# A change to a kernel

A Trainium2 kernel in raw Bass. Each change is traced through the code before it is run; then its result is given, and at the end why.

## The inputs

The reference program's inputs, by name, type and shape:

~~~text
x: float32 [64, 256, 256]
ctx_1024: float32 [64, 77, 256]
L0_xattn_wq: float32 [256, 1024]
L0_xattn_wk: float32 [256, 1024]
L0_xattn_wv: float32 [256, 1024]
L0_xattn_wo: float32 [1024, 256]
L0_xattn_norm_w: float32 [256]
L1_xattn_mq_w: float32 [16, 256, 16]
L1_xattn_mq_b: float32 [16, 16]
L1_xattn_mk_w: float32 [16, 256, 16]
L1_xattn_mk_b: float32 [16, 16]
L1_xattn_mv_w: float32 [16, 256, 16]
L1_xattn_mv_b: float32 [16, 16]
L1_xattn_m_proj_w: float32 [256, 256]
L1_xattn_m_proj_b: float32 [256]
L1_xattn_cq_w: float32 [16, 256, 16]
L1_xattn_cq_b: float32 [16, 16]
L1_xattn_ck_w: float32 [16, 256, 16]
L1_xattn_ck_b: float32 [16, 16]
L1_xattn_cv_w: float32 [16, 256, 16]
L1_xattn_cv_b: float32 [16, 16]
L1_xattn_c_proj_w: float32 [256, 256]
L1_xattn_c_proj_b: float32 [256]
L1_xattn_f_w1: float32 [256, 1024]
L1_xattn_f_b1: float32 [1024]
L1_xattn_f_w2: float32 [1024, 256]
L1_xattn_f_b2: float32 [256]
L1_xattn_ln1_g: float32 [256]
L1_xattn_ln1_b: float32 [256]
L1_xattn_ln2_g: float32 [256]
L1_xattn_ln2_b: float32 [256]
L1_xattn_ln3_g: float32 [256]
L1_xattn_ln3_b: float32 [256]
~~~

## The kernel

This version passes the check below. Parts that the changes do not touch are left out, as marked.

~~~python
from contextlib import ExitStack
import concourse.bass as bass
from concourse import mybir
ALU = mybir.AluOpType
ACT = mybir.ActivationFunctionType
AX_X = mybir.AxisListType.X
AX_XY = mybir.AxisListType.XY
F32 = mybir.dt.float32
F32R = mybir.dt.float32r
BF16 = mybir.dt.bfloat16
P = 128
EPS_RMS = 1e-6
# ... lines 13 to 15 left out
MASKED = -1e30
RINGS = {"bank": 8, "split": 1, "chain": 1, "max": 1, "summed": 1}
FIRST = 24
USES = {
# ... lines 20 to 217 left out
def steps(text):
    order, stages, banks = [], {}, {}
    for word in text.split():
        word, _, taken = word.partition(":")
        step = step_of(word.rstrip("+-"))
# ... lines 223 to 226 left out
def parts_of(text):
    items = []
    for word in text.split():
        word, _, part = word.partition("/")
# ... lines 231 to 237 left out
def tagged(text):
    for word in text.split():
        word, _, taken = word.partition(":")
        word, _, part = word.partition("/")
        name, _, tag = word.partition("@")
# ... lines 243 to 312 left out
def signals(plan):
    given = {r: [] for r in RINGS}
    for key in plan.pe:
        taken = plan.banks[key]
# ... lines 317 to 320 left out
    for step, part, tag in plan.dve:
        uses, key = USES[step[0]], (step, tag)
# ... lines 323 to 332 left out
        for _, _, s in given:
            uses[r][s] += 1
    return uses
class View:
    def __init__(self, of, past):
        self.of, self.past, self.seen = of, past, set()
    def next(self, step):
        self.seen.add(step)
        return self.of[step]
    def source(self, step):
# ... lines 343 to 348 stand in the diff
        opens, closes = opening_steps(plan), closing_steps(plan)
        of = {key: {"place": k, "opens": opens.get(key), "closes": closes.get(key), **{r: [None] * n for r, n in USES[key[0][0]].items()}}
              for k, key in enumerate(plan.steps)}
        for ring, given in signals(plan).items():
            at = [0] * RINGS[ring]
            for key, j, s in given:
                at[s] += 1
                value, total = before[ring][s] + at[s], sum(before[ring]) + sum(at)
                if per_turn is not None:
# ... lines 358 to 363 stand in the diff
            self.views[tag] = View({step: u for (step, t), u in of.items() if t == tag}, older)
    def entry(self, step, tag):
        view = self.views[tag]
        return self.batch[tag], view.next(step), step[0], view
    def pe_steps(self):
        for step, tag in self.plan.pe:
            yield (step, *self.entry(step, tag))
    def act_items(self):
        for step, part, tag in self.plan.act:
            yield (step, part, *self.entry(step, tag))
    def dve_items(self):
        for step, part, tag in self.plan.dve:
# ... lines 376 to 379 left out
def wait(eng, sem, value):
    if not (isinstance(value, int) and value < 1):
        eng.wait_ge(sem, value)
def decoder(nc, x, ctx, w, out):
    NB, T, C = x.shape
    S = ctx.shape[1]
    H = 16
    KT = C // P
    TT = T // P
# ... lines 389 to 399 left out
    with ExitStack() as stack:
        def sb(name, shape, dt=F32):
            return stack.enter_context(nc.sbuf_tensor(name, shape, dt))
        def sem(name):
            return stack.enter_context(nc.semaphore(name))
# ... lines 405 to 408 left out
        def split_pair(names, place):
            for n in names:
                rows, cols = w[n].shape
                wh[n] = place("hi_" + n, [P, rows // P, cols], F32R)
                wl[n] = place("lo_" + n, [P, rows // P, cols], F32R)
        split_pair(split_names, sb)
        keys_of = nc.dram_tensor("keys_of", [M0, P, NB * S], F32, kind="Internal").ap()
        values_of = nc.dram_tensor("values_of", [NB * S, H * D0], F32, kind="Internal").ap()
        cross_keys = nc.dram_tensor("cross_keys", [KT, 2, P, NB * S], F32, kind="Internal").ap()
# ... lines 418 to 424 stand in the diff
        bias_h, minus_bias = sb("bias_h", [P, MF]), sb("minus_bias", [P, MF])
        qbias = sb("qbias", [P, 2, KT])
        kbias = sb("kbias", [P, 2, KT, 2])
        row = sb("row", [P, 3, C])
        head_of32 = sb("head_of32", [P, H], F32R)
        xin = sb("xin", [P, TT, C])
        stats = sb("stats", [P, 3, TT, 6])
        mv = sb("mv", [P, 3, TT, 2])
        q0T = sb("q0T", [P, M0, T])
        k0bd = sb("k0bd", [P, M0, 2, S])
        kcbd = sb("kcbd", [P, KT, 2, S])
        vc = sb("vc", [P, H // 2, 3 * D1])
        x1 = sb("x1", [P, TT, C])
        xr = sb("xr", [P, TT, C])
# ... lines 439 to 453 stand in the diff
        with ExitStack() as early:
            def early_sb(name, shape, dt=F32):
                return early.enter_context(nc.sbuf_tensor(name, shape, dt))
            split_pair(early_names, early_sb)
            cin = early_sb("cin", [P, WINDOWS, C])
            ctT = [(early_sb(f"cTh{i}", [P, KT, GROUP * S], F32R), early_sb(f"cTl{i}", [P, KT, GROUP * S], F32R))
# ... lines 460 to 463 left out
            vcring = early_sb("vcring", [P, VCRING, H // 2, 3 * D1])
        split_pair(late_names, sb)
        xTh, xTl = sb("xTh", [P, KT, T], F32R), sb("xTl", [P, KT, T], F32R)
        v0 = sb("v0", [P, H * D0])
# ... lines 468 to 476 stand in the diff
        def flat(tile):
            return tile[:].rearrange("p k q -> p (k q)")
        full = [sem(f"full{i}") for i in range(RINGS["bank"])]
        free = [sem(f"free{i}") for i in range(RINGS["bank"])]
        maxed = sem("maxed")
        hi_done = sem("hi_done")
        logged, m_ready = [sem(f"logged{i}") for i in range(3)], [sem(f"m_ready{i}") for i in range(3)]
        aggregating = sem("aggregating")
        chain = sem("chain")
        x_in, xres_in, c_in = sem("x_in"), sem("xres_in"), sem("c_in")
        x_used, x1_used = sem("x_used"), sem("x1_used")
        batch_in, batch_read = ({n: sem(n + what) for n in BATCH} for what in ("_in", "_read"))
        stored = {n: [sem(f"{n}_stored{i}") for i in range(places)]
                  for n, places in (("k0", KRING), ("kc", KCRING), ("v0", VRING), ("vc", VCRING))}
        stat_ready = [sem(f"stat_ready{i}") for i in range(3)]
        rstd_ready = [sem(f"rstd_ready{i}") for i in range(3)]
        norm_ready = [sem(f"norm_ready{i}") for i in range(3)]
        x1_ready, xr_ready = sem("x1_ready"), sem("xr_ready")
        y_ready, y_stored = sem("y_ready"), sem("y_stored")
        summed_up, rows_in = sem("summed_up"), sem("rows_in")
        w_in = [sem(f"w_in{i}") for i in range(14)]
        w_hi, w_lo = sem("w_hi"), sem("w_lo")
        hidden_spread, value_spread, rows_made = sem("hidden_spread"), sem("value_spread"), sem("rows_made")
        consts_in, consts_made, tables_made = sem("consts_in"), sem("consts_made"), sem("tables_made")
        setup_step = sem("setup_step")
        def bank(s):
            return ps[:, s, :]
        x_v = x.rearrange("b (t p) c -> b p t c", p=P)
        out_v = out.rearrange("b (t p) c -> b p t c", p=P)
# ... lines 506 to 514 stand in the diff
                                                    and WEIGHTS[x[0][1]][2] is None)}
        LO_COUNT = {step[1]: k + 1 for k, step in enumerate(x[0] for x in HEAD.dve if x[0][0] == "w")}
        BIAS = {"mq": 0, "mk": 1, "mv": 2, "cq": 3}
        def staged(i):
            rows, cols = w[WEIGHTS[i][0]].shape
            return WEIGHTS[i][3][:, 0:rows // P * cols].rearrange("p (k n) -> p k n", n=cols)
# ... lines 521 to 530 left out
            run(Counts(TAIL, behind, (NB - 3, NB - 2, NB - 1), past=Counts(LOOP, last_turn, None), past_tags={0: 0, 1: 2}))
        def probs_slot(step, r):
            n = step[0]
            if n == "tr0":
# ... lines 535 to 543 stand in the diff
            if step == ("turn", 0):
                return xTh[:], xTl[:], KT, T
# ... lines 546 to 552 stand in the diff
            return zTh[:, :, ts], zTl[:, :, ts], KT, P
        def tokens(w):
            return min(P, GROUP * S - w * P)
        def windows(j):
# ... lines 557 to 574 left out
        def _(sp):
# ... lines 576 to 581 left out
            def context_windows(g):
# ... lines 583 to 586 left out
                sp.dma_start(cin[0:GROUP * S - full_rows, WINDOWS - 1, :], rows[full_rows:]).then_inc(c_in, 16)
            def load_batch(name, b):
# ... lines 589 to 596 left out
                elif name == "v0":
                    sp.dma_start(v0[0:S, :], batch_at(values_b, b, "a s n -> (a s) n")).then_inc(ready, 16)
# ... lines 599 to 615 left out
            sp.dma_start(row[:, :, :], w["rows"].unsqueeze(0).to_broadcast([P, 3, C])).then_inc(rows_in, 16)
            def run(part):
                for step, b, u, n, c in part.pe_steps():
# ... lines 619 to 639 left out
                    if u["closes"] and more:
                        s, v, _ = u["bank"][-1]
                        sp.wait_ge(full[s], v)
                        sp.sem_inc(batch_read[u["closes"]], 1)
                        load_batch(u["closes"], b + 1)
            def early_step(step, u, n):
                s, v, _ = u["bank"][0]
                if n == "b":
                    after = {"f1": ("wo0", "f1"), "mq": ("cp", "mq")}.get(WEIGHTS[step[1]][0])
                    if after:
                        sp.wait_ge(free[s], v)
                        split_over(after[1])
                        load(after[0])
                elif n == "ct":
                    if step[2] == (WINDOWS - 1) // 2 and step[1] + 1 < GROUPS:
                        sp.wait_ge(full[s], v)
                        context_windows(step[1] + 1)
                elif n == "ka":
                    g, hf, m = step[1:]
                    sp.wait_ge(free[s], v)
# ... lines 660 to 669 left out
                elif n == "va":
                    g, wi, h = step[1:]
                    sp.wait_ge(free[s], v)
# ... lines 673 to 682 left out
                    return tensor[b]
                return tensor[bass.ds(b, 1)].rearrange("a p t c -> (a p) t c")
            orders(sp, run)
            sp.wait_ge(y_stored, 16 * NB + 16)
# ... lines 687 to 693 stand in the diff
            nc.gpsimd.memset(k0bd[:], 0.0).then_inc(consts_made, 1)
# ... lines 695 to 701 stand in the diff
            def inverse_root(stage, ready, ts):
                pool.wait_ge(stat_ready[stage], ready)
                nc.gpsimd.tensor_tensor(rstd[:, stage, ts], veps[:, stage, ts], minus_half[:, ts],
                                        ALU.pow).then_inc(rstd_ready[stage], 1)
            def run(part):
                for step, b, u, n, c in part.pe_steps():
                    if n == "rms":
                        inverse_root(0, b + 1, slice(0, TT))
# ... lines 710 to 712 left out
                    elif n == "norm" and step[1] > 1:
# ... lines 714 to 717 left out
                        nc.gpsimd.tensor_tensor(xr[:, t, :], xs[:, t, :], row[:, k - 1, :], ALU.add).then_inc(xr_ready, 1)
                    elif n == "norm" and step[1] == 1:
# ... lines 720 to 723 left out
                        nc.gpsimd.tensor_tensor(x1[:, t, :], x1[:, t, :], row[:, 0, :], ALU.add).then_inc(x1_ready, 1)
            orders(pool, run)
        @block.scalar
        def _(act):
            def copy(o, i):
                return nc.scalar.copy(o, i)
            def landed(u, j=0):
                s, v, _ = u["bank"][j]
                act.wait_ge(full[s], v)
                return s
            def value_columns(dst, src, s):
                for e in range(2):
                    ins = copy(dst[:, :, 2 * D1 * e:2 * D1 * e + D1],
                               src.rearrange("p (g e d) -> p e g d", e=2, d=D1)[:, e])
                ins.then_inc(free[s], 1)
            def exponential_sums(u, j, w, heads, width, signal=None):
                (s, _, _), (_, _, total) = u["bank"][j], u["max"][j]
# ... lines 741 to 757 stand in the diff
                k = key_count(step) if step[0] == "ka" else value_count(step)
                if k >= places:
                    act.wait_ge(stored[name][k % places], 16 * (k // places))
                return k % places
            def pair_keys(dst, s, width, which):
                for m in range(KT):
                    for e in range(2):
                        ins = nc.scalar.activation(dst[:, m, e, :], bank(s)[:, m * width:(m + 1) * width], ACT.Identity,
                                                   bias=kbias[:, which, m, e:e + 1], scale=parity[:, e:e + 1])
                ins.then_inc(free[s], 1)
            def run(part):
                for step, r, b, u, n, c in part.act_items():
                    if n in ("turn", "pv", "pv0"):
                        hi, _, rows, cols = split_tile(step)
# ... lines 772 to 774 left out
                        copy(hi, bank(s)[:, 0:rows * cols].rearrange("p (a b) -> p a b", b=cols)).then_inc(hi_done, 1)
                    elif n == "q0":
                        s = landed(u)
                        copy(q0T[:, 2 * step[1]:2 * step[1] + 2, :],
                             bank(s).rearrange("p (a b) -> p a b", b=T)).then_inc(free[s], 1)
# ... lines 780 to 787 left out
                    elif n == "ka":
                        s, m = landed(u), step[3]
                        place = ring_free(step)
                        if m < M0:
                            copy(kring[:, place, :], bank(s)[:, 0:HALF]).then_inc(free[s], 1)
                            continue
                        act.wait_ge(tables_made, 1)
                        for e in range(2):
                            ins = nc.scalar.activation(kcring[:, place, e, :], bank(s)[:, 0:HALF], ACT.Identity,
                                                       bias=kbias[:, 1, m - M0, e:e + 1], scale=parity[:, e:e + 1])
                        ins.then_inc(free[s], 1)
                    elif n == "va":
                        s, t, h = landed(u), tokens(step[2]), step[3]
                        place = ring_free(step)
                        if h < 2:
                            copy(vring[0:t, place, :], bank(s)[0:t, :]).then_inc(free[s], 1)
                        else:
                            value_columns(vcring[0:t, place, :, :], bank(s)[0:t, 0:C], s)
                    elif n == "v1":
                        s = landed(u)
                        value_columns(v1[:, :, :, :].rearrange("p t g d -> p (t g) d"), bank(s), s)
# ... lines 809 to 825 stand in the diff
                        copy(dst[:, :, :, t * P:(t + 1) * P],
                             bank(s)[0:S, :].rearrange("p (a e q) -> p a e q", a=2, e=2)).then_inc(free[s], 1)
                    elif n == "sk2":
                        s = landed(u, r)
                        nc.scalar.activation(probs_slot(step, r)[0:S], bank(s)[0:S, :], ACT.Exp).then_inc(free[s], 1)
                    elif n in ("skA", "skB"):
                        s = landed(u, r)
                        nc.scalar.activation(probs_slot(step, r), bank(s), ACT.Exp).then_inc(free[s], 1)
                    elif n == "w":
# ... lines 835 to 837 left out
                        src = staged(i)
                        for k in pieces(i):
                            if g is None:
                                ins = nc.scalar.copy(wh[name][:, k, :], src[:, k, :])
                            else:
                                ins = nc.scalar.activation(wh[name][:, k, :], src[:, k, :], ACT.Copy,
                                                           scale=gain[:, g, k.start:k.stop])
                        ins.then_inc(w_hi, 1)
                    elif n == "q1":
                        s = landed(u)
# ... lines 848 to 854 stand in the diff
                        if isinstance(b, int) and b == 0:
                            act.wait_ge(tables_made, 2)
                        pair_keys(k1bd, landed(u), T, 0)
                if part.settle:
                    for s, v in part.taken_by(CARRIED_SUMS):
                        act.wait_ge(free[s], v)
            act.wait_ge(consts_in, 16 * 4)
            act.wait_ge(consts_made, 9)
# ... lines 863 to 865 left out
        def _(dve):
# ... lines 867 to 871 left out
            def small_tables():
# ... lines 873 to 879 left out
                dve.sem_inc(tables_made, 1)
# ... lines 881 to 884 left out
            def shifted_tables():
# ... lines 886 to 888 left out
                dve.sem_inc(tables_made, 1)
            def split_low(i):
                n, g, _, _ = WEIGHTS[i]
                src = staged(i)
                dve.wait_ge(w_hi, HI_COUNT[i])
                for k in pieces(i):
                    scale = 1.0 if g is None else gain[:, g, k.start:k.stop]
# ... lines 896 to 898 left out
            def add_product(u, i):
                n, _, shifted, _ = WEIGHTS[i]
                (s, v, _), = u["bank"]
                dve.wait_ge(full[s], v)
                if shifted is None:
# ... lines 904 to 906 left out
                    dve.sem_inc(free[s], 1)
                    dve.sem_inc(rows_made, 1)
# ... lines 909 to 911 left out
                dve.sem_inc(free[s], 1)
                if n == "f1":
# ... lines 914 to 916 left out
                    dve.sem_inc(hidden_spread, 1)
                if n == "mv":
# ... lines 919 to 922 left out
                    dve.sem_inc(value_spread, 1)
            for bank_free in free:
                dve.sem_inc(bank_free, FIRST)
            dve.wait_ge(consts_in, 16 * 4)
            dve.wait_ge(consts_made, 9)
            def link(u, j, ins):
                _, v, _ = u["chain"][j]
                ins.then_inc(chain, 1)
                dve.wait_ge(chain, v)
            def statistics(u, src, stage, eps, tiles=range(TT)):
# ... lines 933 to 935 left out
                dve.sem_inc(aggregating, 1)
# ... lines 937 to 948 left out
            def normalise(src, stage, value, dst, tiles=range(TT)):
                dve.wait_ge(rstd_ready[stage], value)
                for t in tiles:
                    if stage == 0:
                        ins = nc.vector.tensor_scalar(dst[:, t, :], src[:, t, :], rstd[:, 0, t:t + 1], None, ALU.mult)
                    else:
                        ins = nc.vector.tensor_scalar(dst[:, t, :], src[:, t, :], mv[:, stage, t, 0:1],
                                                      rstd[:, stage, t:t + 1], ALU.subtract, ALU.mult)
                ins.then_inc(norm_ready[stage], 1)
            def low_part(u, j, hi, lo, a, b, rows=P):
                (s, _, _), (_, _, n) = u["bank"][j], u["split"][j]
                dve.wait_ge(hi_done, n)
                src = bank(s)[0:rows, 0:a * b].rearrange("p (a b) -> p a b", b=b)
                nc.vector.tensor_tensor(lo, src, hi, ALU.subtract).then_inc(free[s], 1)
            def maxima(u, j, dst, heads, width):
                s, v, _ = u["bank"][j]
# ... lines 965 to 970 stand in the diff
                if k >= places:
                    dve.wait_ge(stored[name][k % places], 16 * (k // places))
                return k % places
            def run(part):
                for step, r, b, u, n, c in part.dve_items():
# ... lines 976 to 981 left out
                    elif n == "ct":
# ... lines 983 to 990 left out
                        ins.then_inc(free[s], 1)
                    elif n == "ka":
                        m = step[3]
                        (s, v, _), = u["bank"]
                        dve.wait_ge(full[s], v)
                        place = ring_free(step)
                        if m < M0:
                            nc.vector.tensor_copy(kring[:, place, :], bank(s)[:, 0:HALF]).then_inc(free[s], 1)
# ... lines 999 to 1002 left out
                        ins.then_inc(free[s], 1)
                    elif n == "va":
                        t, h = tokens(step[2]), step[3]
                        (s, v, _), = u["bank"]
                        dve.wait_ge(full[s], v)
                        place = ring_free(step)
                        nc.vector.tensor_copy(vring[0:t, place, :], bank(s)[0:t, :]).then_inc(free[s], 1)
# ... lines 1010 to 1012 left out
                    elif n == "stat":
                        k, t = step[1:]
                        (s, v, _), = c.of[("wo", t) if k == 1 else ("proj", k - 1, t)]["bank"]
                        dve.wait_ge(free[s], v)
# ... lines 1017 to 1024 left out
                    elif n in ("turn", "pv", "pv0"):
                        hi, lo, rows, cols = split_tile(step)
                        if step == ("turn", 0):
                            dve.wait_ge(hi_done, u["split"][0][2])
                            dve.sem_inc(x_used, 1)
                        low_part(u, 0, hi.bitcast(F32), lo, rows, cols)
                    elif n == "qs0":
                        t, g = step[1:]
                        hs = slice(4 * g, 4 * g + 4)
                        if r == 0:
                            maxima(u, 0, negmax[0][:, t, hs], 4, S)
                            continue
                        s = u["bank"][0][0]
                        dve.wait_ge(summed_up, u["summed"][0][2])
                        link(u, 0, nc.vector.reciprocal(over[:, t, hs], sums[0][:, t, hs]))
                        nc.vector.tensor_tensor(rows_of_four(t, g).rearrange("p (h k) -> p h k", h=4),
                                                bank(s)[:, 0:4 * S].rearrange("p (h k) -> p h k", h=4),
# ... lines 1042 to 1057 stand in the diff
                    elif n == "wo":
                        (s, v, _), = u["bank"]
                        t = step[1]
                        dve.wait_ge(full[s], v)
                        dve.wait_ge(xres_in, b * 16 + 16)
                        nc.vector.tensor_tensor(x1[:, t, :], bank(s)[:, 0:C], x1[:, t, :],
                                                ALU.add).then_inc(free[s], 1)
                    elif n == "proj":
                        k, t = step[1:]
                        (s, v, _), = u["bank"]
                        dve.wait_ge(full[s], v)
# ... lines 1069 to 1074 left out
                        nc.vector.tensor_tensor(xs[:, t, :], bank(s)[:, 0:C], (x1 if k == 1 else xr)[:, t, :],
                                                ALU.add).then_inc(free[s], 1)
                        if k == 1 and ("proj", 1, 1 - t) in c.seen:
                            for tile in range(TT):
                                (s, v, _), = c.of[("proj", 1, tile)]["bank"]
                                dve.wait_ge(free[s], v)
                            dve.sem_inc(x1_used, 1)
                    elif n == "h":
                        (s, v, _), = u["bank"]
                        dve.wait_ge(full[s], v)
# ... lines 1085 to 1098 left out
                        ins.then_inc(free[s], 1)
                    elif n == "f2":
                        (s, v, _), = u["bank"]
                        t = step[1]
                        dve.wait_ge(full[s], v)
                        dve.wait_ge(xr_ready, b * 4 + 3 + t)
                        nc.vector.tensor_tensor(y[:, t, :], bank(s)[:, 0:C], xr[:, t, :],
                                                ALU.add).then_inc(y_ready, 1)
                        dve.wait_ge(y_ready, b * 2 + t + 1)
                        dve.sem_inc(free[s], 1)
            dve.sem_inc(y_stored, 16)
            orders(dve, run)
        @block.tensor
        def _(pe):
            for bank_full in full:
                pe.sem_inc(bank_full, FIRST)
            pe.wait_ge(consts_made, 9)
            for _ in range(10):
                pe.wait_ge(consts_made, 9)
            def take_bank(u, j=0):
                s, v, _ = u["bank"][j]
# ... lines 1120 to 1133 stand in the diff
                s = take_bank(u)
                n, _, shifted, _ = WEIGHTS[i]
                src = staged(i)
                pe.wait_ge(w_in[i], 16)
                if shifted is not None:
                    pe.wait_ge(consts_in, 16 * 4)
                    for m in range(src.shape[2] // P):
                        for k in range(KT):
                            ins = pe.matmul(bank(s)[:, m:m + 1], src[:, k, m * P:(m + 1) * P], shift[:, shifted, k:k + 1],
                                            start=(k == 0), stop=(k == KT - 1))
                else:
                    e = ("mp", "cp", "f2").index(n)
                    pe.wait_ge(hidden_spread if n == "f2" else value_spread, 1)
# ... lines 1147 to 1149 left out
                ins.then_inc(full[s], 1)
# ... lines 1151 to 1161 left out
            def columns_product(u, name, m0, th, tl):
# ... lines 1163 to 1168 left out
                ins.then_inc(full[s], 1)
            def rows_product(u, name, tiles, th, tl):
                s = take_bank(u)
                for i, t in enumerate(tiles):
                    ts = slice(t * P, (t + 1) * P)
                    for k in range(KT):
                        ins = three(bank(s)[:, i * C:(i + 1) * C], th[:, k, ts], tl[:, k, ts],
                                    wh[name][:, k, :], wl[name][:, k, :], k == 0, k == KT - 1)
                ins.then_inc(full[s], 1)
            def tail_product(u, name, th, tl, t):
# ... lines 1179 to 1183 left out
                ins.then_inc(full[s], 1)
            def run(part):
                for step, b, u, n, c in part.pe_steps():
# ... lines 1187 to 1190 left out
                    elif n == "turn":
# ... lines 1192 to 1196 left out
                        else:
                            t = step[2]
                            place, count = norm_place(g, b, t)
                            pe.wait_ge(norm_ready[place], count)
                            ins = turn_tiles(s, z1 if g == 1 else z, range(t, t + 1))
                        ins.then_inc(full[s], 1)
                    elif n == "ct":
# ... lines 1204 to 1212 left out
                        ins.then_inc(full[s], 1)
                    elif n == "ka":
# ... lines 1215 to 1224 left out
                        ins.then_inc(full[s], 1)
                    elif n == "va":
                        g, wi, h = step[1:]
                        name, cols = ("wv0", slice(512 * h, 512 * h + 512)) if h < 2 else ("cv", slice(0, C))
# ... lines 1229 to 1236 left out
                        ins.then_inc(full[s], 1)
# ... lines 1238 to 1242 left out
                    elif n == "qs0":
# ... lines 1244 to 1246 left out
                        for j in range(2):
                            m = 2 * g + j
                            ins = pe.matmul(bank(s)[:, j * 2 * S:(j + 1) * 2 * S], q0T[:, m, t * P:(t + 1) * P],
                                            k0bd[:, m, :, :], start=True, stop=True)
                        ins.then_inc(full[s], 1)
                    elif n == "qs2":
                        t = step[1]
                        landed(c, u, step)
                        for m in range(KT):
# ... lines 1256 to 1262 stand in the diff
                    elif n in ("qsA", "qsB"):
                        landed(c, u, step)
                        for m in range(KT) if n == "qsA" else step[1:2]:
                            for r in range(4):
# ... lines 1267 to 1282 stand in the diff
                        for t in range(TT):
                            ins = pe.transpose(bank(s)[:, t * P:(t + 1) * P], mparts[:, t, :, :, :]
                                               .rearrange("p g a h -> p (g a h)").bitcast(F32), ident[:])
                        ins.then_inc(full[s], 1)
                    elif n == "tr0":
# ... lines 1288 to 1290 left out
                        for j in range(4):
                            ins = pe.transpose(bank(s)[0:S, j * P:(j + 1) * P], rows_of_four(t, g)[:, j * S:(j + 1) * S],
                                               ident[:])
                        ins.then_inc(full[s], 1)
                    elif n == "sk2":
                        m = step[1]
                        landed(c, u, step)
                        for e in range(2):
                            for r in range(4):
# ... lines 1300 to 1310 stand in the diff
                    elif n in ("skA", "skB"):
                        landed(c, u, step)
                        ks, qs, ms = (slice(0, P), slice(0, T), step[1:2]) if n == "skA" else (slice(P, T), slice(P, T), range(KT))
                        heads = [(m, e) for m in ms for e in range(2)]
                        cols = 512 // len(heads)
# ... lines 1316 to 1333 stand in the diff
                    elif n == "pv0":
                        i = step[1]
                        s = take_bank(u)
                        landed(c, u, step)
                        for j in range(2):
                            for e in range(2):
                                h = 4 * i + 2 * j + e
                                ins = pe.matmul(bank(s)[D0 * e:D0 * e + D0, j * T:(j + 1) * T], v0[0:S, D0 * h:D0 * h + D0],
                                                probs_slot(("tr0", 0, i), e)[0:S, j * T:(j + 1) * T], start=True, stop=True)
                        ins.then_inc(full[s], 1)
                    elif n == "pv":
# ... lines 1345 to 1347 left out
                        for e in range(2):
                            for r in range(4):
# ... lines 1350 to 1357 left out
                                ins = pe.matmul(bank(s)[rows, 0:T], lhs, p, start=(e == 0), stop=(k == 2 and e == 1),
                                                skip_group_check=True)
# ... lines 1360 to 1366 left out
                        ins.then_inc(full[s], 1)
# ... lines 1368 to 1372 left out
                    elif n == "q1":
                        landed(c, u, step)
                        if step[1] == 1:
                            columns_product(u, "mq", 0, z1Th, z1Tl)
                        else:
                            columns_product(u, "cq", 0, zTh, zTl)
# ... lines 1379 to 1381 left out
                    elif n == "v1":
                        landed(c, u, step)
                        rows_product(u, "mv", range(TT), z1Th, z1Tl)
# ... lines 1385 to 1391 stand in the diff
                    elif n == "f2":
                        landed(c, u, step)
                        tail_product(u, "f2", hTh, hTl, step[1])
                if part.settle:
                    for s, v in part.taken_by([step for step, _ in CARRIED]):
                        pe.wait_ge(free[s], v)
            orders(pe, run)
def kernel(**inputs):
# ... lines 1400 to 1403 left out
    heads = lambda a: np.ascontiguousarray(a.transpose(1, 0, 2).reshape(a.shape[1], -1))
    cols = lambda *vs: np.ascontiguousarray(
# ... lines 1406 to 1427 left out
~~~

## The check

Each version is built for the chip and then run in the instruction-level simulator with its race detector on. The run must end, and the outputs must be finite and agree with the reference within bounds. A version can fail by a data race, a semaphore race, a deadlock, NaN or inf, wrong values, a read of memory that it has not written, or a refusal by the build. The simulator fills memory that was never written with NaN and refuses most reads of bytes that still belong to an earlier tile.

## Change 1, to the kernel above

~~~diff
--- before.py
+++ after.py
@@ -343,6 +343,21 @@
         if step in self.of:
             return self.of[step]
         return self.past.of.get(step) if self.past else None
+FREED_BY_DVE = ("turn", "pv", "pv0", "ct", "qs0", "wo", "proj", "f2", "h")
+def freeing_places(plan):
+    places = {}
+    for engine, items in (("act", plan.act), ("dve", plan.dve)):
+        for k, (step, part, tag) in enumerate(items):
+            if (step[0] in FREED_BY_DVE) == (engine == "dve"):
+                places[(step, tag), 0 if engine == "dve" or part == "" else part] = (engine, k)
+    return places
+def latest(found):
+    last = {}
+    for current, u in found:
+        for (s, v, _), (engine, k) in zip(u["bank"], u["freed"]):
+            if engine not in last or (current, k) > last[engine][0]:
+                last[engine] = ((current, k), s, v)
+    return [(s, v) for _, s, v in last.values()]
 class Counts:
     def __init__(self, plan, before, batch, per_turn=None, turn=0, past=None, past_tags=None, settle=False):
         self.plan, self.batch, self.settle = plan, batch, settle
@@ -358,6 +373,10 @@
                     value = turn * per_turn[ring][s] + value
                     total = turn * sum(per_turn[ring]) + total
                 of[key][ring][j] = (s, value, total)
+        places = freeing_places(plan)
+        for key, u in of.items():
+            if "bank" in u:
+                u["freed"] = [places.get((key, j)) for j in range(len(u["bank"]))]
         self.views = {}
         for tag in {key[1] for key in plan.steps}:
             older = past.views[past_tags[tag]] if past and tag in past_tags else None
@@ -418,7 +437,8 @@
         cross_values = nc.dram_tensor("cross_values", [NB * S, H // 2 * 3 * D1], F32, kind="Internal").ap()
         ident = sb("ident", [P, P])
         identb = sb("identb", [P, P], BF16)
-        causal = sb("causal", [P, P], BF16)
+        before = sb("before", [P, T], BF16)
+        causal = before[:, T - P:T]
         small = sb("small", [P, 18])
         parity, minus_half, msq = small[:, 0:2], small[:, 2:4], small[:, 4:6]
         veps, rstd = (small[:, a:a + 6].rearrange("p (s t) -> p s t", t=TT) for a in (6, 12))
@@ -439,15 +459,14 @@
         xs = sb("xs", [P, TT, C])
         z = sb("z", [P, TT, C])
         z1 = sb("z1", [P, TT, C])
-        q1T = sb("q1T", [P, KT, T])
+        q1T = [sb("q1T0", [P, KT, T])]
         k1bd = sb("k1bd", [P, KT, 2, T])
         v1 = sb("v1", [P, TT, H // 2, 3 * D1])
         y = xr
-        negmax = [sb(f"negmax{i}", [P, TT, H]) for i in range(2)]
-        sums = [sb(f"sums{i}", [P, TT, H]) for i in range(2)]
-        logs = sb("logs", [P, TT, H])
+        negmax = [sb(f"negmax{i}", [P, TT, H]) for i in range(3)]
+        sums = [sb(f"sums{i}", [P, TT, H]) for i in range(3)]
+        logs = [sb(f"logs{i}", [P, TT, H]) for i in range(2)]
         mparts = sb("mparts", [P, TT, 4, 2, H], F32R)
-        maxT = sb("maxT", [P, T], F32R)
         over = sb("over", [P, TT, H])
         probs0 = sb("probs0", [P, 4, 512])
         probs1 = sb("probs1", [P, 8, 512])
@@ -468,9 +487,12 @@
         coTh, coTl = sb("coTh", [P, M0, T], F32R), sb("coTl", [P, M0, T], F32R)
         zTh, zTl = sb("zTh", [P, KT, T], F32R), sb("zTl", [P, KT, T], F32R)
         z1Th, z1Tl = sb("z1Th", [P, KT, T], F32R), sb("z1Tl", [P, KT, T], F32R)
-        rows0 = sb("rows0", [P, 2, 4 * S])
+        q1T += [sb("q1T1", [P, KT, T])]
+        maxT = [sb(f"maxT{i}", [P, T], F32R) for i in range(2)]
+        aTh, aTl = sb("aTh", [P, KT, T], F32R), sb("aTl", [P, KT, T], F32R)
+        rows0 = [sb(f"rows0_{i}", [P, 2, 4 * S]) for i in range(TT)]
         hTh, hTl = coTh, coTl
-        tables = logs[:, :, :].rearrange("p t h -> p (t h)")
+        tables = logs[1][:, :, :].rearrange("p t h -> p (t h)")
         gain = tables[:, 0:4 * KT].rearrange("p (g k) -> p g k", k=KT)
         shift = tables[:, 4 * KT:7 * KT].rearrange("p (g k) -> p g k", k=KT)
         bias = tables[:, 7 * KT:13 * KT].rearrange("p (g k) -> p g k", k=KT)
@@ -506,9 +528,9 @@
         half = [probs1[:, 4 * i:4 * i + 4, :].rearrange("p a b -> p (a b)") for i in range(2)]
         pair = [k1bd[:, m].rearrange("p a b -> p (a b)") for m in range(2)]
         WEIGHTS = [("wk0", None, None, flat(q0T)), ("ck", None, None, pair[0]), ("wv0", None, None, flat(probs0)),
-                   ("cv", None, None, pair[1]), ("wq0", 0, None, half[0]), ("f1", 3, 2, half[1]), ("mq", 1, 0, flat(q1T)),
+                   ("cv", None, None, pair[1]), ("wq0", 0, None, half[0]), ("f1", 3, 2, half[1]), ("mq", 1, 0, flat(q1T[0])),
                    ("mk", 1, 0, flat(z1)), ("mv", 1, 0, flat(x1)), ("mp", None, None, pair[0]), ("cq", 2, 1, pair[1]),
-                   ("cp", None, None, flat(q1T)), ("f2", None, None, half[0]), ("wo0", None, None, half[1])]
+                   ("cp", None, None, flat(q1T[0])), ("f2", None, None, half[0]), ("wo0", None, None, half[1])]
         NUMBER = {n: i for i, (n, _, _, _) in enumerate(WEIGHTS)}
         HI_COUNT = {step[1]: k + 1 for k, step in enumerate(x[0] for x in HEAD.act if x[0][0] == "w")}
         ROW_COUNT = {n: k + 1 for k, n in enumerate(WEIGHTS[x[0][1]][0] for x in HEAD.dve if x[0][0] == "b"
@@ -535,9 +557,7 @@
                 return probs0[:, 2 * r + step[2] % 2, :]
             return probs1[:, (4 if n == "skB" or n == "sk2" and step[1] == 0 else 0) + r, :]
         def rows_of_four(t, g):
-            if t == 0:
-                return rows0[:, g % 2, :]
-            return q0T[:, 2 * g:2 * g + 2, :].rearrange("p a q -> p (a q)")[:, 0:4 * S]
+            return rows0[t][:, g % 2, :]
         def norm_place(k, b, t):
             return (2, b * 2 + t + 1) if k == 1 else (1, b * 4 + 2 * k - 4 + t + 1)
         def split_tile(step):
@@ -546,7 +566,7 @@
             if step[0] == "pv0":
                 return coTh[:, 2 * step[1]:2 * step[1] + 2, :], coTl[:, 2 * step[1]:2 * step[1] + 2, :], 2, T
             if step[0] == "pv":
-                return zTh[:, step[2]:step[2] + 1, :], zTl[:, step[2]:step[2] + 1, :], 1, T
+                return aTh[:, step[2]:step[2] + 1, :], aTl[:, step[2]:step[2] + 1, :], 1, T
             ts = slice(step[2] * P, step[2] * P + P)
             if step[1] == 1:
                 return z1Th[:, :, ts], z1Tl[:, :, ts], KT, P
@@ -687,7 +707,7 @@
         @block.gpsimd
         def _(pool):
             nc.gpsimd.memset(ident[:], 0.0).then_inc(consts_made, 1)
-            nc.gpsimd.memset(causal[:], 0.0).then_inc(consts_made, 1)
+            nc.gpsimd.memset(before[:], 0.0).then_inc(consts_made, 1)
             nc.gpsimd.memset(minus_half[:], -0.5).then_inc(consts_made, 1)
             nc.gpsimd.memset(vcring[:], 0.0).then_inc(consts_made, 1)
             nc.gpsimd.memset(v1[:], 0.0).then_inc(consts_made, 1)
@@ -695,7 +715,7 @@
             pool.wait_ge(consts_made, 6)
             nc.gpsimd.affine_select(out=ident[:], in_=ident[:], compare_op=ALU.not_equal, fill=1.0, base=0,
                                     pattern=[[-1, P]], channel_multiplier=1).then_inc(consts_made, 1)
-            nc.gpsimd.affine_select(out=causal[:], in_=causal[:], compare_op=ALU.is_ge, fill=MASKED, base=0,
+            nc.gpsimd.affine_select(out=causal, in_=causal, compare_op=ALU.is_ge, fill=MASKED, base=0,
                                     pattern=[[-1, P]], channel_multiplier=1).then_inc(consts_made, 1)
             pool.wait_ge(consts_made, 8)
             nc.gpsimd.tensor_copy(identb[:], ident[:]).then_inc(consts_made, 1)
@@ -741,17 +761,12 @@
                 act.wait_ge(maxed, total)
                 for i, (t, h) in enumerate(heads):
                     scores = bank(s)[:, i * width:(i + 1) * width]
-                    ins = nc.scalar.activation(scores, scores, ACT.Exp, bias=negmax[w][:, t, h:h + 1],
+                    ins = nc.scalar.activation(scores, scores, ACT.Exp, bias=negmax[w][:, t, h:h + 1], scale=-1.0 if w == 1 else 1.0,
                                                accum_out=sums[w][:, t, h:h + 1])
                 ins.then_inc(signal or free[s], 1)
             def summed(c, reader):
                 found = [(st in c.of, c.source(st)) for st in LOOP_ORDER if st[0] in SUMMED[reader[1]]]
-                taken = [u for _, u in sorted((x for x in found if x[1]), key=lambda x: (x[0], x[1]["place"]))]
-                last = {}
-                for of in taken:
-                    for s, v, _ in of["bank"]:
-                        last[s] = v
-                for s, v in last.items():
+                for s, v in latest([x for x in found if x[1]]):
                     act.wait_ge(free[s], v)
             def ring_free(step):
                 name, places = made(step)
@@ -809,17 +824,17 @@
                     elif n == "qs0":
                         exponential_sums(u, 0, 0, [(step[1], 4 * step[2] + j) for j in range(4)], S, summed_up)
                     elif n == "qs2":
-                        exponential_sums(u, r, 1, [(step[1], 8 * m + 2 * r + e) for m in range(KT) for e in range(2)], S)
+                        exponential_sums(u, r, 2, [(step[1], 8 * m + 2 * r + e) for m in range(KT) for e in range(2)], S)
                     elif n == "qsA":
                         exponential_sums(u, r, 1, [(0, 8 * m + 2 * r + e) for m in range(KT) for e in range(2)], P)
                     elif n == "qsB":
                         exponential_sums(u, r, 1, [(1, 8 * step[1] + 2 * r + e) for e in range(2)], T)
                     elif n == "ln":
                         summed(c, step)
-                        nc.scalar.activation(logs[:], sums[1][:], ACT.Ln).then_inc(logged[step[1]], 1)
+                        nc.scalar.activation(logs[step[1] - 1][:], sums[step[1]][:], ACT.Ln).then_inc(logged[step[1]], 1)
                     elif n == "mt":
                         s = landed(u)
-                        copy(maxT[:], bank(s)[:, 0:T]).then_inc(free[s], 1)
+                        copy(maxT[step[1] - 1][:], bank(s)[:, 0:T]).then_inc(free[s], 1)
                     elif n == "tr0":
                         s, (t, g) = landed(u), step[1:]
                         dst = probs0[0:S, g % 2::2, :].rearrange("p e (a q) -> p a e q", q=T)
@@ -848,7 +863,7 @@
                         if isinstance(b, int) and b == 0:
                             act.wait_ge(tables_made, 2)
                         for m in range(KT):
-                            ins = nc.scalar.activation(q1T[:, m, :], bank(s)[:, m * T:(m + 1) * T], ACT.Identity,
+                            ins = nc.scalar.activation(q1T[step[1] - 1][:, m, :], bank(s)[:, m * T:(m + 1) * T], ACT.Identity,
                                                        bias=qbias[:, step[1] - 1, m:m + 1], scale=float(D1) ** -0.5)
                         ins.then_inc(free[s], 1)
                     elif n == "k1":
@@ -965,6 +980,16 @@
                 dve.wait_ge(full[s], v)
                 nc.vector.tensor_reduce(dst, bank(s)[:, 0:heads * width].rearrange("p (h k) -> p h k", h=heads),
                                         AX_X, ALU.max, negate=True).then_inc(maxed, 1)
+            def masked_maxima(u, j, t, heads, width):
+                s, v, _ = u["bank"][j]
+                dve.wait_ge(full[s], v)
+                nc.vector.tensor_copy(minus_half[:, 0:1], msq[:, 0:1])
+                for i, h in enumerate(heads):
+                    scores = bank(s)[:, i * width:(i + 1) * width]
+                    ins = nc.vector.tensor_tensor_reduce(out=scores, in0=scores, in1=before[:, T - width:T], scale=-1.0,
+                                                         scalar=-2.0 * MASKED, op0=ALU.add, op1=ALU.min,
+                                                         accum_out=negmax[1][:, t, h:h + 1])
+                ins.then_inc(maxed, 1)
             def ring_free(step):
                 name, places = made(step)
                 k = key_count(step) if step[0] == "ka" else value_count(step)
@@ -1042,16 +1067,16 @@
                                                 over[:, t, hs].unsqueeze(2).to_broadcast([P, 4, S]),
                                                 ALU.mult).then_inc(free[s], 1)
                     elif n == "qs2":
-                        maxima(u, r, negmax[1][:, step[1], :].rearrange("p (m r e) -> p r m e", m=KT, e=2)[:, r], 4, S)
+                        maxima(u, r, negmax[2][:, step[1], :].rearrange("p (m r e) -> p r m e", m=KT, e=2)[:, r], 4, S)
                     elif n == "qsA":
-                        maxima(u, r, negmax[1][:, 0, :].rearrange("p (m r e) -> p r m e", m=KT, e=2)[:, r], 4, P)
+                        masked_maxima(u, r, 0, [8 * m + 2 * r + e for m in range(KT) for e in range(2)], P)
                     elif n == "qsB":
-                        m = step[1]
-                        maxima(u, r, negmax[1][:, 1, 8 * m + 2 * r:8 * m + 2 * r + 2], 2, T)
+                        masked_maxima(u, r, 1, [8 * step[1] + 2 * r + e for e in range(2)], T)
                     elif n == "ln":
                         dve.wait_ge(logged[step[1]], b + 1)
-                        link(u, 0, nc.vector.tensor_tensor(negmax[1][:], negmax[1][:], logs[:], ALU.subtract))
-                        src = negmax[1][:, :, :].unsqueeze(2).to_broadcast([P, TT, 4, H])
+                        link(u, 0, nc.vector.tensor_tensor(negmax[step[1]][:], negmax[step[1]][:], logs[step[1] - 1][:],
+                                                                 ALU.subtract))
+                        src = negmax[step[1]][:, :, :].unsqueeze(2).to_broadcast([P, TT, 4, H])
                         link(u, 1, nc.vector.tensor_copy(mparts[:, :, :, 0, :], src))
                         nc.vector.tensor_tensor(mparts[:, :, :, 1, :], src, mparts[:, :, :, 0, :].bitcast(F32),
                                                 ALU.subtract).then_inc(m_ready[step[1]], 1)
@@ -1120,14 +1145,9 @@
                 wait(pe, free[s], v - 1)
                 return s
             def landed(c, u, reader):
-                last = {}
                 found = [(st in c.of, c.source(st)) for st in sources(reader)]
-                for _, taken in sorted((x for x in found if x[1]), key=lambda x: (x[0], x[1]["place"])):
-                    for s, v, _ in taken["bank"]:
-                        last[s] = v
-                for s, v in last.items():
-                    if s not in [x[0] for x in u["bank"][:1]]:
-                        pe.wait_ge(free[s], v)
+                for s, v in latest([x for x in found if x[1]]):
+                    pe.wait_ge(free[s], v)
             def have(n):
                 pe.wait_ge(w_lo, LO_COUNT[NUMBER[n]])
             def bias_product(u, i):
@@ -1256,7 +1276,7 @@
                             for r in range(4):
                                 s = take_bank(u, r) if m == 0 else u["bank"][r][0]
                                 rs = slice(32 * r, 32 * r + 32)
-                                ins = pe.matmul(bank(s)[:, m * 2 * S:(m + 1) * 2 * S], q1T[rs, m, t * P:(t + 1) * P],
+                                ins = pe.matmul(bank(s)[:, m * 2 * S:(m + 1) * 2 * S], q1T[1][rs, m, t * P:(t + 1) * P],
                                                 kcbd[rs, m, :, :], start=True, stop=True)
                                 if m == KT - 1:
                                     ins.then_inc(full[s], 1)
@@ -1267,16 +1287,13 @@
                                 s = take_bank(u, r) if n == "qsB" or m == 0 else u["bank"][r][0]
                                 rs = slice(32 * r, 32 * r + 32)
                                 if n == "qsA":
-                                    pe.matmul(bank(s)[:, m * 2 * P:(m + 1) * 2 * P], q1T[rs, m, 0:P], k1bd[rs, m, :, 0:P],
-                                              start=(m == 0), stop=False, skip_group_check=True)
+                                    ins = pe.matmul(bank(s)[:, m * 2 * P:(m + 1) * 2 * P], q1T[0][rs, m, 0:P], k1bd[rs, m, :, 0:P],
+                                                    start=(m == 0), stop=(m == KT - 1), skip_group_check=True)
                                 else:
-                                    pe.matmul(bank(s), q1T[rs, m, P:2 * P], k1bd[rs, m, :, :], start=True,
-                                              stop=False, skip_group_check=True)
-                        for s, _, _ in u["bank"]:
-                            heads = 4 if n == "qsA" else 2
-                            diagonal = bank(s).rearrange("p (h k) -> p h k", h=heads)[:, :, 512 // heads - P:]
-                            pe.matmul(diagonal, identb[:], causal[:].unsqueeze(1).to_broadcast([P, heads, P]),
-                                      start=False, stop=True, skip_group_check=True).then_inc(full[s], 1)
+                                    ins = pe.matmul(bank(s), q1T[0][rs, m, P:2 * P], k1bd[rs, m, :, :], start=True,
+                                                    stop=True, skip_group_check=True)
+                                if n == "qsB" or m == KT - 1:
+                                    ins.then_inc(full[s], 1)
                     elif n == "mt":
                         s = take_bank(u)
                         pe.wait_ge(m_ready[step[1]], b + 1)
@@ -1300,11 +1317,11 @@
                                 s, rs = take_bank(u, r) if e == 0 else u["bank"][r][0], slice(32 * r, 32 * r + 32)
                                 h = 8 * m + 2 * r + e
                                 pe.matmul(bank(s)[0:S, e * T:(e + 1) * T], head_of32[rs, h:h + 1].to_broadcast([32, S]),
-                                          maxT[rs, :], start=(e == 0), stop=False, skip_group_check=True)
+                                          maxT[1][rs, :], start=(e == 0), stop=False, skip_group_check=True)
                         for e in range(2):
                             for r in range(4):
                                 s, rs = u["bank"][r][0], slice(32 * r, 32 * r + 32)
-                                ins = pe.matmul(bank(s)[0:S, e * T:(e + 1) * T], kcbd[rs, m, e, :], q1T[rs, m, :], start=False,
+                                ins = pe.matmul(bank(s)[0:S, e * T:(e + 1) * T], kcbd[rs, m, e, :], q1T[1][rs, m, :], start=False,
                                                 stop=(e == 1), skip_group_check=True)
                                 if e == 1:
                                     ins.then_inc(full[s], 1)
@@ -1316,18 +1333,18 @@
                         for r in range(4):
                             s = take_bank(u, r)
                             diagonal = bank(s).rearrange("p (h q) -> p h q", q=cols)[:, :, 0:P]
-                            pe.matmul(diagonal, causal[:], identb[:].unsqueeze(1).to_broadcast([P, len(heads), P]),
+                            pe.matmul(diagonal, causal, identb[:].unsqueeze(1).to_broadcast([P, len(heads), P]),
                                       start=True, stop=False, skip_group_check=True)
                         for j, (m, e) in enumerate(heads):
                             for r in range(4):
                                 s, rs = u["bank"][r][0], slice(32 * r, 32 * r + 32)
                                 h = 8 * m + 2 * r + e
                                 pe.matmul(bank(s)[:, j * cols:(j + 1) * cols], head_of32[rs, h:h + 1].to_broadcast([32, P]),
-                                          maxT[rs, qs], start=False, stop=False, skip_group_check=True)
+                                          maxT[0][rs, qs], start=False, stop=False, skip_group_check=True)
                         for j, (m, e) in enumerate(heads):
                             for r in range(4):
                                 s, rs = u["bank"][r][0], slice(32 * r, 32 * r + 32)
-                                ins = pe.matmul(bank(s)[:, j * cols:(j + 1) * cols], k1bd[rs, m, e, ks], q1T[rs, m, qs], start=False,
+                                ins = pe.matmul(bank(s)[:, j * cols:(j + 1) * cols], k1bd[rs, m, e, ks], q1T[0][rs, m, qs], start=False,
                                                 stop=(j == len(heads) - 1), skip_group_check=True)
                                 if j == len(heads) - 1:
                                     ins.then_inc(full[s], 1)
@@ -1385,7 +1402,7 @@
                     elif n == "proj":
                         k, t = step[1:]
                         landed(c, u, step)
-                        rows_product(u, "mp" if k == 1 else "cp", range(t, t + 1), zTh, zTl)
+                        rows_product(u, "mp" if k == 1 else "cp", range(t, t + 1), aTh, aTl)
                     elif n == "h":
                         landed(c, u, step)
                         columns_product(u, "f1", 2 * step[1], zTh, zTl)
~~~

### Trace

1. The diff in order.
- `freeing_places`, `latest` and `u["freed"]`: one wait per freeing engine replaces one wait per bank.
- `before` [P, T] bf16 replaces `causal`, which becomes its last 128 columns.
- `q1T`, `negmax`, `sums`, `logs`, `maxT` and `rows0` get more copies; `aTh`/`aTl` are new; `tables` lies over `logs[1]`.
- Weight staging names `q1T[0]`; `rows_of_four` leaves q0T; `pv` writes aT.
- Pool memsets `before` and selects on `causal`.
- `exponential_sums` gets scale -1 for w == 1; `qs2` uses index 2.
- `summed` and `landed` use `latest`.
- `masked_maxima` is new on VectorE and also writes `minus_half[:, 0:1]`.
- `ln`, `mt`, `q1`, `qs2`, `qsA`, `qsB`, `sk2`, `skA`, `skB` and `proj` take the renamed buffers; the mask matmuls of `qsA`/`qsB` go.

2. Does `latest` lose a wait? For each engine it keeps the entry with the greatest `(current, k)`, where k is the index in that engine's plan. Suppose sources are freed by ScalarE at k = 4, 5, 9 and VectorE at k = 3, 7. The waits become ScalarE's bank for k = 9 and VectorE's for k = 7. The Trainium skill gives ScalarE and VectorE strict FIFO queues, and the increments ride on engine instructions or follow waits, so the last release stands for earlier ones. `qs0` has two VectorE parts; the second overwrites the key at index 0, and its normalising multiply is what frees the bank. Entries from the past view sort lower because `current` is False. The printed logic holds; the plan strings and `parts_of` are left out.

3. The removed exclusion `if s not in [x[0] for x in u["bank"][:1]]` only adds a wait on a release of a source already issued, whose value is not beyond the reader's own `v - 1`. No cycle is visible.

4. Is the mask right? `before` is zero, then `causal = before[:, T - P:T]` keeps 0 where p - j >= 0 and puts -1e30 elsewhere. For `qsA` width = 128, so `before[:, 128:256]` is the triangle over keys 0 to 127. For `qsB` width = 256: columns 0 to 127 are zero and 128 to 255 the triangle for rows of tile 1. Both are right. The memset and the select each still count one, and `pool.wait_ge(consts_made, 6)` stands between them; VectorE waits for 9 before any read.

5. Arithmetic of `tensor_tensor_reduce`: score + mask, times -1, gives -score or +1e30. The minimum from 2e30 gives -max, stored in `negmax[1]`. ScalarE then forms exp(-1 * (-score) + negmax) = exp(score - max), and masked columns give exp(-1e30) = 0. Sign and scale agree. Operands: one PSUM input, one bf16 SBUF input, fp32 output to PSUM, which the Trainium skill permits VectorE. The output overlays in0 exactly, with the same pattern.

6. Do the heads of `masked_maxima` match the sums? For `qsA`, r = 1: heads 2, 3, 10, 11 at columns 0, 128, 256, 384; `exponential_sums` uses the same list. For `qsB`, m = 1, r = 3: heads 14, 15 at columns 0 and 256. The last instruction carries `maxed`, one increment per part as before.

7. PSUM groups: `qsA` m = 0 starts, m = 1 accumulates into clear bits at other columns, thus overwriting, and signals `full` at m = 1. `qsB` is one start/stop matmul with one increment per bank. Increment counts stay at one per bank.

8. Copies: `ln` step 1 uses `negmax[1]`, `sums[1]`, `logs[0]`; step 2 uses `negmax[2]`, `sums[2]`, `logs[1]`. `qs2` writes index 2 on both VectorE and ScalarE. `q1` writes `q1T[step[1] - 1]`, and readers take 0 for qsA/qsB/skA/skB and 1 for qs2/sk2. `maxT` follows the same indices. `logs[1]` overlays the tables, but its first write is in the cross-attention `ln`, later than the old one. `pv` fills aT and both `proj` steps read aT; `turn` still fills zT for `cq` and `h`. These close by name. The SBUF total cannot be formed from the printed lines.

9. What does `nc.vector.tensor_copy(minus_half[:, 0:1], msq[:, 0:1])` touch? `small[:, 2:4]` is `minus_half`, memset once to -0.5 by Pool; msq is columns 4:6. Nothing printed restores -0.5. Pool reads it as the exponent in `nc.gpsimd.tensor_tensor(rstd[:, stage, ts], veps[:, stage, ts], minus_half[:, ts], ALU.pow)`. Column 0 is tile 0's exponent, read for stage 0 with `slice(0, TT)` and for the layer norms too.

10. Is that write ordered with Pool's reads? Pool waits only on `stat_ready[stage]`, then reads, then increments `rstd_ready[stage]`. VectorE learns of the read's end only in `normalise`, through `dve.wait_ge(rstd_ready[stage], value)`. `masked_maxima` waits only on `full[s]`, which comes from TensorE and concerns scores. The scheduled steps interleave several batches (`orders` runs the tail over three), and statistics and normalisation are separate steps. If a `qsA` or `qsB` part lies between a `stat_ready` and its `normalise`, the copy overlaps Pool's pow with nothing between them. There are at least eight such parts per batch. The exact plan lines are left out.

11. If every read were ordered, the value would still fail: after the first `qsA`, tile 0's later rstd is veps raised to a mean-square term instead of -0.5, so the later layer norms scale tile 0 wrongly.

12. Weighing: the mask rewrite, signs, copies and waits hold where printed. The copy into `minus_half` is a cross-engine write to a constant Pool keeps reading, with no semaphore of its own. Wrong values follow on any schedule; the detector should meet the unordered VectorE write and Pool read first, given the interleaving. A data race is forecast, with wrong values as the alternative.

Verdict before the run: it fails with a data race (chance of passing: 4 in 100).

### Result

The version failed with a data race.

~~~text
RaceCondition: Single-core race (core 0)
WRITE(small) without proper synchronization with prior op WRITE(small) which is DVE instruction #318, but this WRITE is only synchronized with DVE instructions through #317.
Prior Instruction I-3426 : DVE TensorCopy wait:S[full1]>=67 out=[dt.float32@small_set+2:[[18, 128], [1, 1]]] in=[dt.float32@small_set+4:[[18, 128], [1, 1]]] 
Current Instruction I-3430 : DVE TensorCopy wait:S[full0]>=67 out=[dt.float32@small_set+2:[[18, 128], [1, 1]]] in=[dt.float32@small_set+4:[[18, 128], [1, 1]]] 
~~~

## Trying a fix

Steps 9 to 11 found the faulty line, the copy from `msq[:, 0:1]` into `minus_half[:, 0:1]`. The message's out at `small_set+2` and in at `small_set+4` are those columns; I-3426 and I-3430 are two such copies, waiting on full1 and full0, both at 67. VectorE met itself, instruction #318 against a wait through #317, before Pool.

~~~diff
--- before.py
+++ after.py
@@ -984,5 +984,4 @@
                 s, v, _ = u["bank"][j]
                 dve.wait_ge(full[s], v)
-                nc.vector.tensor_copy(minus_half[:, 0:1], msq[:, 0:1])
                 for i, h in enumerate(heads):
                     scores = bank(s)[:, i * width:(i + 1) * width]
~~~

Without the copy, `minus_half` keeps Pool's -0.5 and nothing on VectorE writes it, so both this race and the one with Pool's pow go. No semaphore count or space changes, since the copy carried no increment. What remains is whatever it hid: the in-place `tensor_tensor_reduce`, the thinned waits of `latest`, which leave some releases covered only by queue order, and the value of the masked maxima. These read soundly, but the plan strings are left out. Chance of passing: 77 in 100.

The patched version passed the check.

The pass confirms that the copy was the whole fault the check met; the patched version was not run on a chip. Deleting the write cures the fault, adds no order and gives up no part of the change, since the only printed reader of the copied value is Pool's `pow`, which needs -0.5 there. The forecast's "nothing on VectorE writes it" holds for the printed lines only. The pass tests the mask arithmetic and the `latest` waits together, and neither alone.

## Why change 1 failed

The deciding rule is in the message: the checker does not take VectorE's program order as synchronisation between two writes of the same bytes. The copy carries no `then_inc`, and by the message no wait on VectorE before the next copy covers it. Before the change `maxima` wrote only into `negmax`, and no printed VectorE line wrote `minus_half`.

The same line would harm a chip by its value. Pool uses `minus_half`, memset to -0.5, as the `ALU.pow` exponent, so tile 0's later `rstd` would take a foreign exponent. That is by the code; not run.

The trace in hindsight. The forecast had the right line and the wrong pair. Step 9 decided the case by finding the copy into `minus_half`.

Step 12 is false in "the detector should meet the unordered VectorE write and Pool read first": the reported pair is two VectorE copies. No step tested the copy against its own next trip.

Step 10's overlap with Pool rested on left-out plan lines and stays not run. Step 11's wrong exponent follows from the code but was not run either, and its "mean-square term" rests on the name `msq`, whose writer is left out. The patched version lacks both faults, since the copy is gone.

The patched version keeps the mask arithmetic and the `latest` waits of steps 2 to 8, and passes the check with them.

To carry over. When a change adds an instruction to a per-part helper in raw Bass, check its write against the same instruction's next trip on the same engine. If both trips write the same bytes on VectorE, look for an increment and a wait, or an explicit drain, between them that cover the first write. Then check who else reads the target as a constant.
